# A change to a kernel

A Trainium2 kernel in Tile for eight cores. Each change is traced through the code before it is run; then its result is given, and at the end why.

## The inputs

From the reference program:

~~~python
kernel_name = 'mk_macaron_d1_jaxref_r8_930874'
~~~

The reference program's inputs, by name, type and shape, before any split over the cores:

~~~text
L0_attn_x: bfloat16 [32, 256, 128]
L0_attn_W_qkv: bfloat16 [128, 384]
L0_attn_W_out: bfloat16 [128, 128]
L0_ffn_router_w: bfloat16 [8, 128]
L0_ffn_w1: bfloat16 [128, 1536]
L0_ffn_w2: bfloat16 [1536, 128]
~~~

## The kernel

This version passes the check below.

~~~python
import numpy as np
import concourse.bass as bass
from concourse import mybir
F16 = mybir.dt.float16
BF = mybir.dt.bfloat16
F32 = mybir.dt.float32
ALU = mybir.AluOpType
AF = mybir.ActivationFunctionType
NB = 4
T = 256
WIDTHS = [128] * 4 + [256] * 4
CHUNK_EXPERT = [e for e in range(8) for _ in range(WIDTHS[e] // 128)]
NCH = len(CHUNK_EXPERT)
SUM_SCALE = 1.0 / T
H_SCALE = 0.5
Y_SCALE = 0.5 / H_SCALE ** 2
def input_shard_spec():
    return {"L0_attn_x": (("core_a", "core_b", "hbm"), None, None)}
def _bf16(a):
    import ml_dtypes
    return np.asarray(a, np.float32).astype(ml_dtypes.bfloat16)
def _const_bf():
    ident = np.eye(128)
    center = np.eye(128) - 1.0 / 128
    ones = np.full((128, 2), 1.0 / 128)
    return _bf16(np.concatenate([ident, center, ones], 1))
def _const_f16():
    ident = np.eye(128, dtype=np.float32)
    inv = 1.0 / 500000.0 ** (np.arange(0, 8, 2, dtype=np.float32) / 8)
    t = 2 * np.arange(128)[:, None] + np.arange(2)[None, :]
    ang = t.astype(np.float32)[:, :, None] * inv[None, None, :]
    ang = np.tile(np.concatenate([ang, ang], -1), (1, 1, 16))
    cos, sin = np.cos(ang), np.sin(ang) * np.tile(np.repeat([-1.0, 1.0], 4), 16)
    sc = 8 ** -0.5
    cs = np.concatenate([cos * sc, cos, sin * sc, sin], -1).reshape(128, 1024)
    c = np.arange(128)
    blk = (c[:, None] // 8 == c[None, :] // 8) * SUM_SCALE
    return np.concatenate([ident, ident / Y_SCALE, cs, blk, blk], 1).astype(np.float16)
def kernel(tc, ins, outs):
    nc = tc.nc
    x, out = ins["L0_attn_x"], outs[0]
    with (
        tc.sbuf_pool(name="const", bufs=1) as cp,
        tc.sbuf_pool(name="work", bufs=1) as wp,
        tc.sbuf_pool(name="keep", bufs=1) as kp,
        tc.psum_pool(name="ph", bufs=2) as ph,
        tc.psum_pool(name="pt", bufs=2) as pt,
        tc.psum_pool(name="pm", bufs=1) as pm,
    ):
        nc.scalar.preload_act_table_set("natural_log_exp_and_others")
        w1 = cp.tile([128, 1536], BF, name="w1")
        nc.scalar.dma_start(out=w1[:, 0:512], in_=ins["L0_ffn_w1"][:, 0:512])
        nc.scalar.dma_start(out=w1[:, 512:1536], in_=ins["L0_ffn_w1"][:, 512:1536])
        cb = cp.tile([128, 258], BF, name="cb")
        nc.sync.dma_start(out=cb[:], in_=nc.inline_tensor(_const_bf(), name="ctab_bf")[:, :])
        identb, center, onesb = cb[:, 0:128], cb[:, 128:256], cb[:, 256:257]
        x_sb = kp.tile([128, NB, 2, 128], BF, name="x_sb")
        xv = x[:, :, :].rearrange("b (p n) d -> p b n d", n=2)
        nc.sync.dma_start(out=x_sb[:, 0:2], in_=xv[:, 0:2])
        rw = cp.tile([8, 128], BF, name="rw")
        nc.sync.dma_start(out=rw[:], in_=ins["L0_ffn_router_w"][:, :])
        const = cp.tile([128, 1536], F16, name="const")
        cdram = nc.inline_tensor(_const_f16(), name="ctab")
        nc.sync.dma_start(out=const[:, 0:256], in_=cdram[:, 0:256])
        nc.sync.dma_start(out=x_sb[:, 2:4], in_=xv[:, 2:4])
        ident, identy = const[:, 0:128], const[:, 128:256]
        cs = const[:, 256:1280].rearrange("p (n c) -> p n c", n=2)
        kvmask = const[:, 1280:1536]
        w2 = cp.tile([128, NCH, 128], BF, name="w2")
        nc.scalar.dma_start(out=w2[:], in_=ins["L0_ffn_w2"].rearrange("(c p) d -> p c d", p=128))
        wqkv = cp.tile([128, 384], BF, name="wqkv")
        nc.sync.dma_start(out=wqkv[:], in_=ins["L0_attn_W_qkv"][:, :])
        nc.sync.dma_start(out=const[:, 256:1536], in_=cdram[:, 256:1536])
        wout = cp.tile([128, 128], BF, name="wout")
        nc.sync.dma_start(out=wout[:], in_=ins["L0_attn_W_out"][:, :])
        eps = cp.tile([128, 1], F32, name="eps")
        nc.gpsimd.memset(eps[:], 1e-5)
        zero = cp.tile([128, 512], BF, name="zero")
        nc.vector.memset(zero[:], 0.0)
        warm = pt.tile([128, 512], F32, name="warm", tag="ye")
        for i in range(7):
            nc.tensor.matmul(warm[:], lhsT=zero[:, 0:128], rhs=zero[:], start=True, stop=True)
        xT0 = kp.tile([128, 2, 4, 128], F16, name="xT0")
        w1c = cp.tile([128, 1536], F16, name="w1c")
        def transpose_x(grp):
            tp = pm.tile([128, 4, 128], BF, name=f"tp{grp}", tag="m0")
            for n in range(4):
                nc.tensor.transpose(tp[:, n], x_sb[:, 2 * grp + n // 2, n % 2], identb)
            nc.vector.tensor_copy(xT0[:, grp], tp[:])
        def center_w1(k, eng):
            wps = ph.tile([128, 512], F32, name=f"wps{k}", tag="h") if k < 2 else pt.tile([128, 512], F32, name=f"wps{k}", tag="ye")
            nc.tensor.matmul(wps[:], lhsT=center, rhs=w1[:, k * 512:(k + 1) * 512], start=True, stop=True)
            dst = w1c[:, k * 512:(k + 1) * 512]
            if eng is nc.scalar:
                nc.scalar.activation(dst, wps[:], AF.Copy)
            else:
                eng.tensor_copy(dst, wps[:])
        transpose_x(0)
        center_w1(0, nc.scalar)
        center_w1(1, nc.vector)
        center_w1(2, nc.scalar)
        def router_weights():
            rst = wp.tile([8, 6], F32, name="rst")
            rmv = wp.tile([8, 2], F32, name="rmv")
            nc.vector.bn_stats(rst[:], rw[:])
            nc.vector.bn_aggr(rmv[:], rst[:])
            rwc = wp.tile([8, 128], F32, name="rwc")
            nc.vector.tensor_scalar(rwc[:], rw[:], rmv[:, 0:1], None, ALU.subtract)
            rwh = wp.tile([8, 2, 128], F16, name="rwh")
            nc.vector.tensor_copy(rwh[:, 0], rwc[:])
            nc.vector.tensor_tensor(rwh[:, 1], rwc[:], rwh[:, 0], ALU.subtract)
            rwt_ps = pm.tile([128, 2, 8], F16, name="rwt_ps", tag="m0")
            for i in range(2):
                nc.tensor.transpose(rwt_ps[:, i], rwh[:, i], ident[0:8, 0:8])
            nc.vector.tensor_copy(rwt[:], rwt_ps[:])
        wall = cp.tile([128, 384], F16, name="wall")
        qkv = [kp.tile([128, 2, 512], F16, name=f"qkv{b}") for b in range(NB)]
        for b in range(NB):
            nc.gpsimd.memset(qkv[b][:, :, 384:512], 1.0)
        def setup_attn():
            wps = pm.tile([128, 384], F32, name="wqps", tag="m0")
            nc.tensor.matmul(wps[:], lhsT=center, rhs=wqkv[:], start=True, stop=True)
            nc.scalar.activation(wall[:], wps[:], AF.Copy)
        def stream_tag(b):
            return f"m{b % 3}"
        def stats(xT, nt, xc, st, name):
            nc.tensor.matmul(xc, lhsT=center, rhs=xT.rearrange("p n t -> p (n t)"), start=True, stop=True)
            sq = wp.tile([128, nt, 128], BF, name=f"sq{name}", tag=f"sq_{name}", bufs=1)
            nc.scalar.activation(sq[:].rearrange("p n t -> p (n t)"), xc, AF.Square)
            yield
            for i in range(nt):
                nc.tensor.matmul(st[:, i:i + 1], lhsT=sq[:, i], rhs=onesb, start=True, stop=True)
            lv = wp.tile([128, nt], F32, name=f"lv{name}", tag=f"lv_{name}", bufs=1)
            nc.scalar.activation(lv[:], st, AF.Ln, bias=eps[:])
            rs = wp.tile([128, nt], F32, name=f"rs{name}", tag=f"rs_{name}", bufs=1)
            nc.scalar.activation(rs[:], lv[:], AF.Exp, scale=-0.5)
            yield
            return lv, rs
        def router(xT, nt, c, name, tag=None):
            w = nt * 128
            if nt == 2:
                ps = pm.tile([128, w + 9 * nt], F32, name=f"xc{name}", tag=tag)
                xc, st, lg = ps[:, 0:w], ps[:, w:w + nt], ps[:, w + nt:]
            else:
                ps = pm.tile([128, w], F32, name=f"xc{name}", tag="m2")
                ps2 = pm.tile([128, 9 * nt], F32, name=f"lg{name}", tag="m1")
                xc, st, lg = ps[:], ps2[:, 0:nt], ps2[:, nt:]
            lg = lg.rearrange("p (n e) -> p n e", e=8)
            lv, rs = yield from stats(xT, nt, xc, st, name)
            for i in range(nt):
                nc.tensor.matmul(lg[:, i], lhsT=xT[:, i], rhs=rwt[:, 0], start=True, stop=False)
                nc.tensor.matmul(lg[:, i], lhsT=xT[:, i], rhs=rwt[:, 1], start=False, stop=True)
            z = wp.tile([128, nt, 16], F32, name=f"z{name}", tag=f"z_{name}", bufs=1)
            nc.vector.tensor_copy(z[:, :, 0:8], lg)
            for i in range(nt):
                nc.vector.max(z[:, i, 8:16], z[:, i, 0:8])
            mask = wp.tile([128, nt, 8], F32, name=f"mask{name}", tag=f"mask_{name}", bufs=1)
            nc.vector.tensor_tensor(mask[:], z[:, :, 0:8], z[:, :, 9:10].to_broadcast([128, nt, 8]), ALU.is_ge)
            p = wp.tile([128, nt, 10], F32, name=f"p{name}", tag=f"p_{name}", bufs=1)
            nc.vector.tensor_tensor(p[:], z[:, :, 0:10], rs[:, :, None].to_broadcast([128, nt, 10]), ALU.mult)
            nc.scalar.activation(p[:], p[:], AF.Exp, scale=-1.0)
            nc.scalar.activation(rs[:], lv[:], AF.Exp, scale=-1.0)
            yield
            nc.vector.tensor_scalar(p[:], p[:], 1e30, 1.0, ALU.min, ALU.add)
            nc.vector.reciprocal(p[:], p[:])
            den = wp.tile([128, nt], F32, name=f"den{name}", tag=f"den_{name}", bufs=1)
            nc.vector.scalar_tensor_tensor(den[:], p[:, :, 8], 1e-20, p[:, :, 9], ALU.add, ALU.add)
            nc.vector.reciprocal(den[:], den[:])
            nc.vector.tensor_tensor(den[:], den[:], rs[:], ALU.mult)
            nc.vector.tensor_tensor(mask[:], p[:, :, 0:8], mask[:], ALU.mult)
            nc.vector.tensor_tensor(c, mask[:], den[:, :, None].to_broadcast([128, nt, 8]), ALU.mult)
            yield
        def hidden(xT, g, units, pool_units, name):
            xin = xT.rearrange("p n t -> p (n t)")
            for k in units:
                h = ph.tile([128, 2, T], F32, name=f"h{name}{k}", tag="h")
                for i in range(2):
                    c = 2 * k + i
                    nc.tensor.matmul(h[:, i], lhsT=w1c[:, c * 128:(c + 1) * 128], rhs=xin, start=True, stop=True)
                r = wp.tile([128, 2, T], F16, name=f"r{name}{k}", tag=f"r_{name}", bufs=4)
                nc.scalar.activation(r[:], h[:], AF.Relu, scale=H_SCALE)
                eng = nc.gpsimd if k in pool_units else nc.vector
                eng.tensor_tensor(g[:, 2 * k:2 * k + 2], r[:], r[:], ALU.mult)
                yield
        def make_diag(c, t, half, name, eng):
            dg = wp.tile([128, 4, 128], F16, name=f"dg{name}{t}{half}", tag=f"dg_{name}", bufs=1)
            eng.tensor_tensor(dg[:], ident[:, None, :].to_broadcast([128, 4, 128]),
                              c[:, t, half * 4:half * 4 + 4, None].to_broadcast([128, 4, 128]), ALU.mult)
            return dg
        def experts(g, c, t, half, name, diag=None):
            ye = pt.tile([128, 4, 128], F32, name=f"ye{name}{t}{half}", tag="ye")
            for k in ((0, 1, 2, 3) if half == 0 else range(4, NCH)):
                e = CHUNK_EXPERT[k]
                nc.tensor.matmul(ye[:, e % 4], lhsT=g[:, k, t * 128:(t + 1) * 128], rhs=w2[:, k],
                                 start=(k == 0 or CHUNK_EXPERT[k - 1] != e), stop=(k == NCH - 1 or CHUNK_EXPERT[k + 1] != e))
            pe = wp.tile([128, 4, 128], F16, name=f"pe{name}{t}{half}", tag=f"pe_{name}", bufs=4 if c is None else 3)
            if c is None and half == 0:
                nc.vector.tensor_copy(pe[:], ye[:])
            elif c is None or diag is not None:
                nc.scalar.activation(pe[:], ye[:], AF.Copy)
            else:
                nc.vector.tensor_tensor(pe[:], ye[:], c[:, t, half * 4:half * 4 + 4, None].to_broadcast([128, 4, 128]), ALU.mult)
            return pe
        def experts_early(g, b, pes):
            for half in range(2):
                for t in range(2):
                    pes[t, half] = experts(g, None, t, half, f"c{b}")
                    yield
        def weigh(pe, c, t, half):
            for e in range(4):
                nc.vector.tensor_scalar(pe[:, e], pe[:, e], c[:, t, half * 4 + e:half * 4 + e + 1], None, ALU.mult)
        def attn(xT, x2, name):
            tag = stream_tag(int(name))
            ps = pm.tile([128, 258], F32, name=f"xcb{name}", tag=tag)
            _, rs = yield from stats(xT, 2, ps[:, 0:256], ps[:, 256:258], f"b{name}")
            qv = qkv[int(name)]
            for n in range(2):
                qkps = pm.tile([128, 384], F32, name=f"qkps{name}{n}", tag=tag)
                nc.tensor.matmul(qkps[:], lhsT=xT[:, n], rhs=wall[:], start=True, stop=True)
                nc.scalar.activation(qv[:, n, 0:384], qkps[:], AF.Copy, scale=rs[:, n:n + 1])
            yield
            qk = wp.tile([128, 2, 256], F16, name=f"qk{name}", tag=f"qk_{name}", bufs=1)
            rot = wp.tile([128, 2, 256], F16, name=f"rot{name}", tag=f"rot_{name}", bufs=1)
            nc.vector.tensor_tensor(qk[:], qv[:, :, 0:256], cs[:, :, 0:256], ALU.mult)
            src, sn, dst = (a.rearrange("p n (h s j) -> p n h s j", s=2, j=4) for a in (qv[:, :, 0:256], cs[:, :, 256:512], rot[:]))
            for i in range(2):
                nc.vector.tensor_tensor(dst[:, :, :, i], src[:, :, :, 1 - i], sn[:, :, :, i], ALU.mult)
            nc.vector.tensor_tensor(qk[:], qk[:], rot[:], ALU.add)
            yield
            ex = wp.tile([128, 2, 256], F16, name=f"ex{name}", tag=f"ex_{name}", bufs=1)
            nc.vector.tensor_scalar(ex[:], qk[:], 0.0, None, ALU.min)
            nc.scalar.activation(ex[:], ex[:], AF.Exp)
            nc.vector.tensor_scalar(qk[:], qk[:], 0.0, None, ALU.max)
            yield
            f = wp.tile([128, 2, 256], F16, name=f"f{name}", tag=f"f_{name}", bufs=1)
            nc.vector.tensor_tensor(f[:], qk[:], ex[:], ALU.add)
            yield
            kq = pm.tile([128, 512], F32, name=f"kq{name}", tag=tag)
            kv, qtp = kq[:, 0:256], kq[:, 256:512].rearrange("p (n t) -> p n t", n=2)
            for n in range(2):
                nc.tensor.matmul(kv, lhsT=f[:, n, 128:256], rhs=qv[:, n, 256:512], start=(n == 0), stop=(n == 1))
            for n in range(2):
                nc.tensor.matmul(qtp[:, n], lhsT=f[:, n, 0:128], rhs=ident, start=True, stop=True)
            kvm = wp.tile([128, 256], F16, name=f"kvm{name}", tag=f"kvm_{name}", bufs=1)
            nc.vector.tensor_tensor(kvm[:], kv, kvmask, ALU.mult)
            qt = wp.tile([128, 256], F16, name=f"qt{name}", tag=f"qt_{name}", bufs=1)
            nc.scalar.activation(qt[:], kq[:, 256:512], AF.Copy)
            yield
            nd = pm.tile([128, 2, 256], F32, name=f"nd{name}", tag=tag)
            nc.tensor.matmul(nd[:, 1], lhsT=kvm[:, 128:256], rhs=qt[:], start=True, stop=True)
            nc.tensor.matmul(nd[:, 0], lhsT=kvm[:, 0:128], rhs=qt[:], start=True, stop=True)
            rec = wp.tile([128, 256], F32, name=f"rec{name}", tag=f"rec_{name}", bufs=1)
            nc.scalar.activation(rec[:], nd[:, 1], AF.Ln)
            nc.scalar.activation(rec[:], rec[:], AF.Exp, scale=-1.0)
            ot = wp.tile([128, 256], F16, name=f"ot{name}", tag=f"ot_{name}", bufs=1)
            nc.vector.scalar_tensor_tensor(ot[:], rec[:], 1e6 / SUM_SCALE, nd[:, 0], ALU.min, ALU.mult)
            yield
            ap = pm.tile([128, 2, 128], F32, name=f"ap{name}", tag=tag)
            nc.tensor.matmul(ap[:], lhsT=ident, rhs=xT, start=True, stop=False)
            nc.tensor.matmul(ap[:], lhsT=wout[:], rhs=ot[:], start=False, stop=True)
            nc.scalar.activation(x2, ap[:], AF.Copy)
            yield
        def ffn1(g, c, xT, x1, name, by_act):
            dg = {th: make_diag(c, *th, f"a{name}", nc.gpsimd) for th in by_act}
            y = pt.tile([128, 2, 128], F32, name=f"ya{name}", tag="y", bufs=1)
            nc.tensor.matmul(y[:], lhsT=identy, rhs=xT, start=True, stop=False)
            for half in range(2):
                for t in range(2):
                    d = dg.get((t, half))
                    pe = experts(g, c, t, half, f"a{name}", d)
                    for e in range(4):
                        nc.tensor.matmul(y[:, t], lhsT=pe[:, e], rhs=ident if d is None else d[:, e],
                                         start=False, stop=(half + e == 4 and t == 1))
                    yield
            nc.scalar.activation(x1, y[:], AF.Copy, scale=Y_SCALE)
            yield
        PARTS = {b: ((0,), (1,)) if b == NB - 1 else ((0, 1),) for b in range(NB)}
        every = [kp.tile([128, 8, 2, 128], BF, name=f"every{b}") for b in range(NB)]
        recv = {}
        def ffn2(g, c, x2, b, by_act, pes, cc):
            dg = {th: make_diag(c, *th, f"c{b}", nc.gpsimd) for th in by_act}
            for part in PARTS[b]:
                n0, n = part[0], len(part)
                y = pt.tile([128, n, 128], F32, name=f"yc{b}{n0}", tag="y", bufs=1)
                for t in part:
                    nc.tensor.matmul(y[:, t - n0], lhsT=x2[:, t], rhs=identy, start=(t == n0), stop=False)
                for half in range(2):
                    for t in part:
                        d = dg.get((t, half))
                        if pes:
                            pe = pes[t, half]
                            weigh(pe, c, t, half)
                        else:
                            pe = experts(g, c, t, half, f"c{b}", d)
                        for e in range(4):
                            nc.tensor.matmul(y[:, t - n0], lhsT=ident if d is None else d[:, e], rhs=pe[:, e],
                                             start=False, stop=(half + e == 4 and t == part[-1]))
                        yield
                mine = kp.tile([128, n, 128], BF, name=f"mine{b}{n0}")
                nc.scalar.activation(mine[:], y[:], AF.Copy, scale=Y_SCALE)
                dst = every[b][:, :, n0:n0 + n].rearrange("p r n d -> p r (n d)")
                cc.remote_dma_broadcast_einops(dst, mine[:].rearrange("p n d -> p (n d)"), remote_sem=recv[b, n0], repeat="R p f -> S p R f")
                cc.wait_inc(recv[b, n0], 16, acquire=[dst])
            nc.sync.dma_start(out=out.rearrange("(r b) (p n) d -> b p r n d", b=NB, n=2)[b], in_=every[b][:])
            yield
        def run(tasks):
            done, step = set(), dict.fromkeys(tasks, 0)
            while len(done) < len(tasks):
                ready = [k for k, t in tasks.items() if k not in done and all(d in done for d in t[4])]
                k = min(ready, key=lambda k: tasks[k][2] + (tasks[k][3] - tasks[k][2]) * step[k] / tasks[k][1])
                step[k] += 1
                if next(tasks[k][0], "end") == "end":
                    done.add(k)
        def tiles(name):
            return [kp.tile([128, 2, 128], F16, name=f"{name}{b}") for b in range(NB)]
        x1, x2 = tiles("x1_"), tiles("x2_")
        g1 = [kp.tile([128, NCH, T], F16, name=f"g1_{b}") for b in range(NB)]
        g2 = [kp.tile([128, NCH, T], F16, name=f"g2_{b}") for b in range(NB)]
        c1 = [kp.tile([128, 4, 8], F16, name=f"c1_{g}") for g in range(2)]
        c2 = [kp.tile([128, 2, 8], F32 if b == 3 else F16, name=f"c2_{b}") for b in range(NB)]
        def x0(b):
            return xT0[:, b // 2, 2 * (b % 2):2 * (b % 2) + 2]
        def once(f, *args):
            f(*args)
            yield
        tasks = {}
        def add(name, gen, steps, start, end, *after):
            tasks[name] = (gen, steps, start, end, after)
        rwt = cp.tile([128, 2, 8], F16, name="rwt")
        add("rw", once(router_weights), 1, 7.1, 7.1)
        add("xT", once(transpose_x, 1), 1, 10, 10)
        add("setup", once(setup_attn), 1, 14, 14)
        add("R10", router(xT0[:, 0], 4, c1[0][:], "a0"), 5, 6.4, 11)
        add("R11", router(xT0[:, 1], 4, c1[1][:], "a1"), 5, 12, 16, "xT")
        H1_PLAN = ((6.5, 10), (10, 13), (14, 20), (20, 27))
        for b in range(NB):
            at = 17.5 + 6 * b
            add(f"H1{b}", hidden(x0(b), g1[b], range(6), (2, 4) if b == 0 else (0, 2, 4), f"a{b}"), 7, *H1_PLAN[b],
                *(() if b < 2 else ("xT",)))
            c = c1[b // 2][:, 2 * (b % 2):2 * (b % 2) + 2]
            add(f"T1{b}", ffn1(g1[b], c, x0(b), x1[b][:], f"{b}", ((1, 1),) if b else ()), 6, at - 5, at - 0.5, f"H1{b}", f"R1{b // 2}")
            add(f"AT{b}", attn(x1[b][:], x2[b][:], f"{b}"), 11, at, at, f"T1{b}", "setup")
            add(f"R2{b}", router(x2[b][:], 2, c2[b][:], f"c{b}", stream_tag(b)), 5, at, at, f"AT{b}", "R11")
            add(f"H2{b}", hidden(x2[b][:], g2[b], range(6), (0, 2, 4) if b < 3 else (0, 2), f"c{b}"), 7, at + 13, at + 18, f"AT{b}")
        sends = [(b, p[0]) for b in range(NB) for p in PARTS[b]]
        with tc.collective(replica_groups=[list(range(8))], shared_outs=[e[:] for e in every], sems=len(sends)) as cc:
            pes = {}
            add("E3", experts_early(g2[3], 3, pes), 4, 52, 54, "H23")
            recv.update(zip(sends, cc.sems))
            for b in range(NB):
                at = 17.5 + 6 * b
                add(f"T2{b}", ffn2(g2[b], c2[b][:], x2[b][:], b, ((1, 1),) if b < 3 else (), pes if b == 3 else None, cc), 6, at + 18.5, at + 22.5, f"R2{b}", f"H2{b}", *(("E3",) if b == 3 else ()))
            run(tasks)
~~~

## The check

Each version is built for the chip and then run in the instruction-level simulator with its race detector on. The run must end, and the outputs must be finite and agree with the reference within bounds. A version can fail by a data race, a semaphore race, a deadlock, NaN or inf, wrong values, a read of memory that it has not written, or a refusal by the build. The simulator fills memory that was never written with NaN and refuses most reads of bytes that still belong to an earlier tile. Tile gives a tile its slot at its first write; tiles of one tag take their slots in the order in which the code first writes them, while other ready work may be reordered; a deadlock over slots is found when the kernel is built.

## Change 1, to the kernel above

~~~diff
--- before.py
+++ after.py
@@ -14,6 +14,36 @@
 SUM_SCALE = 1.0 / T
 H_SCALE = 0.5
 Y_SCALE = 0.5 / H_SCALE ** 2
+ORDER = """
+    Y100 R10 H101 H100 xT H101 xT H100 H101 H104 setup H104 H100 H132 H132 R10 H104 H103 R10 T1010 R10 H132 R10 H105
+    R10 R10 H103 R10 T1000 R10 R10 H105 H103 H125 R11 R10 H125 H105 H102 R11 H102 H111 H125 R11 R11 H102 H110 R11 R11
+    R11 R11 R10 H111 R11 R11 R10 R10 R11 H113 H111 R10 R10 R11 R10 H110 R11 R10 H113 R10 R10 H115 R10 H110 R11 R10 R11
+    H133 H115 T1010 H133 T1000 H114 T1011 T1011 setup R11 H113 H114 T1000 R11 T1010 T1001 T1011 T1001 H114 R11 R11 R11
+    H112 R11 T1001 H115 H131 R11 T1100 H112 T1001 T1100 T1011 H131 T1101 H135 H112 F100 T1110 H135 H131 H130 AT0 T1110
+    T1101 H133 H130 H134 H135 AT0 H120 T1101 AT0 Y110 T1111 T1111 AT0 H134 T1100 AT0 AT0 H120 H130 H121 T1110 AT0
+    T1101 T1111 H122 H134 AT0 H121 T1300 T1111 AT0 T1300 H123 T1310 T1310 F110 AT0 H122 T1301 AT0 AT0 T1310 AT1 H122
+    T1311 Y130 T1300 AT1 AT0 T1311 H123 T1301 T1310 H120 T1311 AT1 AT0 H124 H123 T1301 AT1 AT0 AT0 T1311 H121 F130 AT0
+    AT1 AT1 H124 AT3 Y120 AT3 T1211 H124 T1200 AT1 T1210 T1200 AT3 AT1 AT3 T1210 AT1 AT0 T1200 AT3 T1201 AT1 AT1 AT0
+    T1211 AT0 AT0 T1201 T1210 T1211 AT0 AT1 T1201 AT1 AT0 T1211 AT0 AT1 F120 AT1 AT0 AT1 AT2 AT3 AT2 AT1 AT3 AT2 AT1
+    AT2 AT3 AT2 AT2 AT1 AT1 AT3 AT2 AT0 AT3 AT1 AT3 AT2 AT0 AT3 AT1 AT3 AT2 H203 R20 AT3 AT1 H200 AT2 H203 R20 Y200
+    AT3 AT2 R20 H201 H203 AT3 R20 AT2 H200 R20 R20 AT3 H201 AT2 H200 H204 R20 R20 AT1 AT2 H205 R20 AT2 H204 AT1 AT3
+    H201 AT3 R20 H205 AT1 AT3 H202 R20 AT3 H204 R20 H205 AT2 AT3 T2000 R20 R20 T2010 AT3 R20 AT1 AT2 AT3 R20 R20 H212
+    R20 H202 AT2 R20 AT3 AT2 H212 R21 R20 AT2 H202 H210 AT3 AT2 T2000 R21 H210 H211 AT2 H212 R21 T2001 T2000 R21 AT3
+    T2010 T2011 AT2 H211 H235 R21 R21 H210 T2011 T2001 AT2 H235 H233 R21 AT2 R21 R23 T2001 R23 T2010 H211 H232 H233
+    T2001 T2011 R21 H232 H233 H230 H235 AT2 F200 H234 R21 H230 Y210 R21 T2110 F200 H232 R23 R23 R23 H231 R21 R23 H234
+    R23 R23 R23 H231 H214 H234 H230 R23 H214 T2311 H231 R23 R21 R21 H215 AT2 R21 H213 T2311 H214 R22 R22 R21 H215 R21
+    R21 T2300 R21 R22 R22 R21 R22 H220 H213 R22 T2300 T2100 R23 H220 H223 R22 H215 R22 T2301 R23 H213 R22 H220 H223
+    R23 H222 T2110 R22 T2301 H221 R22 R23 T2100 H223 R22 R22 T2101 H222 R22 R23 R22 T2100 R23 R22 H222 H225 R22 R22
+    R23 H221 R22 R23 T2111 R22 R23 T2101 H225 T2100 H221 T2311 T2110 T2300 T2101 T2310 T2111 T2301 H224 T2210 T2310
+    T2111 H224 T2210 H225 T2310 F210 T2200 T2210 Y231 H224 T2310 T2200 F210 T2311 T2211 T2201 F231 Y220 T2211 T2201
+    F231 T2200 T2210 T2211 T2201 T2211 F220 F220 Y230 T2300 T2301 F230 F230
+""".split()
+POOL_SQUARES = """
+    H102 H110 H111 H115 H120 H121 H130 H132 H133 H134 H200 H201 H202 H210 H211 H220 H221 H222 H225 H230 H232 H235
+""".split()
+ACT_HALVES = """
+    T1001 T1011 T1101 T1111 T1211 T1310 T1311 T2001 T2100 T2210 T2211
+""".split()
 def input_shard_spec():
     return {"L0_attn_x": (("core_a", "core_b", "hbm"), None, None)}
 def _bf16(a):
@@ -86,7 +116,9 @@
             tp = pm.tile([128, 4, 128], BF, name=f"tp{grp}", tag="m0")
             for n in range(4):
                 nc.tensor.transpose(tp[:, n], x_sb[:, 2 * grp + n // 2, n % 2], identb)
+            yield
             nc.vector.tensor_copy(xT0[:, grp], tp[:])
+            yield
         def center_w1(k, eng):
             wps = ph.tile([128, 512], F32, name=f"wps{k}", tag="h") if k < 2 else pt.tile([128, 512], F32, name=f"wps{k}", tag="ye")
             nc.tensor.matmul(wps[:], lhsT=center, rhs=w1[:, k * 512:(k + 1) * 512], start=True, stop=True)
@@ -95,7 +127,7 @@
                 nc.scalar.activation(dst, wps[:], AF.Copy)
             else:
                 eng.tensor_copy(dst, wps[:])
-        transpose_x(0)
+        list(transpose_x(0))
         center_w1(0, nc.scalar)
         center_w1(1, nc.vector)
         center_w1(2, nc.scalar)
@@ -120,19 +152,23 @@
         def setup_attn():
             wps = pm.tile([128, 384], F32, name="wqps", tag="m0")
             nc.tensor.matmul(wps[:], lhsT=center, rhs=wqkv[:], start=True, stop=True)
+            yield
             nc.scalar.activation(wall[:], wps[:], AF.Copy)
+            yield
         def stream_tag(b):
             return f"m{b % 3}"
-        def stats(xT, nt, xc, st, name):
-            nc.tensor.matmul(xc, lhsT=center, rhs=xT.rearrange("p n t -> p (n t)"), start=True, stop=True)
-            sq = wp.tile([128, nt, 128], BF, name=f"sq{name}", tag=f"sq_{name}", bufs=1)
+        def squares(xT, nt, xc, name):
+            sq = wp.tile([128, nt, 128], BF, name=f"sq{name}")
             nc.scalar.activation(sq[:].rearrange("p n t -> p (n t)"), xc, AF.Square)
-            yield
+            return sq
+        def stats(sq, nt, st, name):
             for i in range(nt):
                 nc.tensor.matmul(st[:, i:i + 1], lhsT=sq[:, i], rhs=onesb, start=True, stop=True)
-            lv = wp.tile([128, nt], F32, name=f"lv{name}", tag=f"lv_{name}", bufs=1)
+            yield
+            lv = wp.tile([128, nt], F32, name=f"lv{name}")
             nc.scalar.activation(lv[:], st, AF.Ln, bias=eps[:])
-            rs = wp.tile([128, nt], F32, name=f"rs{name}", tag=f"rs_{name}", bufs=1)
+            yield
+            rs = wp.tile([128, nt], F32, name=f"rs{name}")
             nc.scalar.activation(rs[:], lv[:], AF.Exp, scale=-0.5)
             yield
             return lv, rs
@@ -146,91 +182,122 @@
                 ps2 = pm.tile([128, 9 * nt], F32, name=f"lg{name}", tag="m1")
                 xc, st, lg = ps[:], ps2[:, 0:nt], ps2[:, nt:]
             lg = lg.rearrange("p (n e) -> p n e", e=8)
-            lv, rs = yield from stats(xT, nt, xc, st, name)
+            nc.tensor.matmul(xc, lhsT=center, rhs=xT.rearrange("p n t -> p (n t)"), start=True, stop=True)
+            yield
             for i in range(nt):
                 nc.tensor.matmul(lg[:, i], lhsT=xT[:, i], rhs=rwt[:, 0], start=True, stop=False)
                 nc.tensor.matmul(lg[:, i], lhsT=xT[:, i], rhs=rwt[:, 1], start=False, stop=True)
-            z = wp.tile([128, nt, 16], F32, name=f"z{name}", tag=f"z_{name}", bufs=1)
+            yield
+            sq = squares(xT, nt, xc, name)
+            yield
+            z = wp.tile([128, nt, 16], F32, name=f"z{name}")
             nc.vector.tensor_copy(z[:, :, 0:8], lg)
+            yield
             for i in range(nt):
                 nc.vector.max(z[:, i, 8:16], z[:, i, 0:8])
-            mask = wp.tile([128, nt, 8], F32, name=f"mask{name}", tag=f"mask_{name}", bufs=1)
+                yield
+            mask = wp.tile([128, nt, 8], F32, name=f"mask{name}")
             nc.vector.tensor_tensor(mask[:], z[:, :, 0:8], z[:, :, 9:10].to_broadcast([128, nt, 8]), ALU.is_ge)
-            p = wp.tile([128, nt, 10], F32, name=f"p{name}", tag=f"p_{name}", bufs=1)
+            yield
+            lv, rs = yield from stats(sq, nt, st, name)
+            p = wp.tile([128, nt, 10], F32, name=f"p{name}")
             nc.vector.tensor_tensor(p[:], z[:, :, 0:10], rs[:, :, None].to_broadcast([128, nt, 10]), ALU.mult)
+            yield
             nc.scalar.activation(p[:], p[:], AF.Exp, scale=-1.0)
+            yield
             nc.scalar.activation(rs[:], lv[:], AF.Exp, scale=-1.0)
             yield
             nc.vector.tensor_scalar(p[:], p[:], 1e30, 1.0, ALU.min, ALU.add)
+            yield
             nc.vector.reciprocal(p[:], p[:])
-            den = wp.tile([128, nt], F32, name=f"den{name}", tag=f"den_{name}", bufs=1)
+            yield
+            den = wp.tile([128, nt], F32, name=f"den{name}")
             nc.vector.scalar_tensor_tensor(den[:], p[:, :, 8], 1e-20, p[:, :, 9], ALU.add, ALU.add)
+            yield
+            nc.vector.tensor_tensor(mask[:], p[:, :, 0:8], mask[:], ALU.mult)
+            yield
             nc.vector.reciprocal(den[:], den[:])
+            yield
             nc.vector.tensor_tensor(den[:], den[:], rs[:], ALU.mult)
-            nc.vector.tensor_tensor(mask[:], p[:, :, 0:8], mask[:], ALU.mult)
+            yield
             nc.vector.tensor_tensor(c, mask[:], den[:, :, None].to_broadcast([128, nt, 8]), ALU.mult)
             yield
-        def hidden(xT, g, units, pool_units, name):
-            xin = xT.rearrange("p n t -> p (n t)")
-            for k in units:
-                h = ph.tile([128, 2, T], F32, name=f"h{name}{k}", tag="h")
-                for i in range(2):
-                    c = 2 * k + i
-                    nc.tensor.matmul(h[:, i], lhsT=w1c[:, c * 128:(c + 1) * 128], rhs=xin, start=True, stop=True)
-                r = wp.tile([128, 2, T], F16, name=f"r{name}{k}", tag=f"r_{name}", bufs=4)
-                nc.scalar.activation(r[:], h[:], AF.Relu, scale=H_SCALE)
-                eng = nc.gpsimd if k in pool_units else nc.vector
-                eng.tensor_tensor(g[:, 2 * k:2 * k + 2], r[:], r[:], ALU.mult)
-                yield
-        def make_diag(c, t, half, name, eng):
-            dg = wp.tile([128, 4, 128], F16, name=f"dg{name}{t}{half}", tag=f"dg_{name}", bufs=1)
-            eng.tensor_tensor(dg[:], ident[:, None, :].to_broadcast([128, 4, 128]),
-                              c[:, t, half * 4:half * 4 + 4, None].to_broadcast([128, 4, 128]), ALU.mult)
-            return dg
-        def experts(g, c, t, half, name, diag=None):
-            ye = pt.tile([128, 4, 128], F32, name=f"ye{name}{t}{half}", tag="ye")
+        def hidden(xT, g, k, pool, tag):
+            h = ph.tile([128, 2, T], F32, name=f"h{tag}{k}", tag="h")
+            for i in range(2):
+                c = 2 * k + i
+                nc.tensor.matmul(h[:, i], lhsT=w1c[:, c * 128:(c + 1) * 128], rhs=xT.rearrange("p n t -> p (n t)"), start=True, stop=True)
+            yield
+            r = wp.tile([128, 2, T], F16, name=f"r{tag}{k}", tag=f"r_{tag}", bufs=4)
+            nc.scalar.activation(r[:], h[:], AF.Relu, scale=H_SCALE)
+            yield
+            eng = nc.gpsimd if pool else nc.vector
+            eng.tensor_tensor(g[:, 2 * k:2 * k + 2], r[:], r[:], ALU.mult)
+            yield
+        def combine_half(y, g, c, t, half, final, by_act, late, ffn, tag):
+            cc = c[:, t, half * 4:half * 4 + 4]
+            diag = ident
+            if by_act:
+                dg = wp.tile([128, 4, 128], F16, name=f"dg{tag}{t}{half}", tag=f"dg{tag}{t}{half}")
+                nc.gpsimd.tensor_tensor(dg[:], ident[:, None, :].to_broadcast([128, 4, 128]), cc[:, :, None].to_broadcast([128, 4, 128]), ALU.mult)
+                yield
+            ye = pt.tile([128, 4, 128], F32, name=f"ye{tag}{t}{half}", tag="ye")
             for k in ((0, 1, 2, 3) if half == 0 else range(4, NCH)):
                 e = CHUNK_EXPERT[k]
                 nc.tensor.matmul(ye[:, e % 4], lhsT=g[:, k, t * 128:(t + 1) * 128], rhs=w2[:, k],
                                  start=(k == 0 or CHUNK_EXPERT[k - 1] != e), stop=(k == NCH - 1 or CHUNK_EXPERT[k + 1] != e))
-            pe = wp.tile([128, 4, 128], F16, name=f"pe{name}{t}{half}", tag=f"pe_{name}", bufs=4 if c is None else 3)
-            if c is None and half == 0:
+            yield
+            pe = wp.tile([128, 4, 128], F16, name=f"pe{tag}{t}{half}", tag=f"pe_{tag}", bufs=4 if late else 3)
+            if by_act or (late and half):
+                nc.scalar.activation(pe[:], ye[:], AF.Copy)
+            elif late:
                 nc.vector.tensor_copy(pe[:], ye[:])
-            elif c is None or diag is not None:
-                nc.scalar.activation(pe[:], ye[:], AF.Copy)
             else:
-                nc.vector.tensor_tensor(pe[:], ye[:], c[:, t, half * 4:half * 4 + 4, None].to_broadcast([128, 4, 128]), ALU.mult)
-            return pe
-        def experts_early(g, b, pes):
-            for half in range(2):
-                for t in range(2):
-                    pes[t, half] = experts(g, None, t, half, f"c{b}")
-                    yield
-        def weigh(pe, c, t, half):
+                nc.vector.tensor_tensor(pe[:], ye[:], cc[:, :, None].to_broadcast([128, 4, 128]), ALU.mult)
+            yield
+            if late:
+                for e in range(4):
+                    if half:
+                        nc.scalar.activation(pe[:, e], pe[:, e], AF.Copy, scale=cc[:, e:e + 1])
+                    else:
+                        nc.vector.tensor_scalar(pe[:, e], pe[:, e], cc[:, e:e + 1], None, ALU.mult)
+                yield
             for e in range(4):
-                nc.vector.tensor_scalar(pe[:, e], pe[:, e], c[:, t, half * 4 + e:half * 4 + e + 1], None, ALU.mult)
+                diag = dg[:, e] if by_act else ident
+                lhsT, rhs = (pe[:, e], diag) if ffn == 1 else (diag, pe[:, e])
+                nc.tensor.matmul(y[0][:, t], lhsT=lhsT, rhs=rhs, start=False, stop=(final and e == 3))
+            yield
         def attn(xT, x2, name):
             tag = stream_tag(int(name))
             ps = pm.tile([128, 258], F32, name=f"xcb{name}", tag=tag)
-            _, rs = yield from stats(xT, 2, ps[:, 0:256], ps[:, 256:258], f"b{name}")
+            nc.tensor.matmul(ps[:, 0:256], lhsT=center, rhs=xT.rearrange("p n t -> p (n t)"), start=True, stop=True)
+            yield
+            sq = squares(xT, 2, ps[:, 0:256], f"b{name}")
+            yield
+            _, rs = yield from stats(sq, 2, ps[:, 256:258], f"b{name}")
             qv = qkv[int(name)]
             for n in range(2):
                 qkps = pm.tile([128, 384], F32, name=f"qkps{name}{n}", tag=tag)
                 nc.tensor.matmul(qkps[:], lhsT=xT[:, n], rhs=wall[:], start=True, stop=True)
+                yield
                 nc.scalar.activation(qv[:, n, 0:384], qkps[:], AF.Copy, scale=rs[:, n:n + 1])
-            yield
+                yield
             qk = wp.tile([128, 2, 256], F16, name=f"qk{name}", tag=f"qk_{name}", bufs=1)
             rot = wp.tile([128, 2, 256], F16, name=f"rot{name}", tag=f"rot_{name}", bufs=1)
             nc.vector.tensor_tensor(qk[:], qv[:, :, 0:256], cs[:, :, 0:256], ALU.mult)
+            yield
             src, sn, dst = (a.rearrange("p n (h s j) -> p n h s j", s=2, j=4) for a in (qv[:, :, 0:256], cs[:, :, 256:512], rot[:]))
             for i in range(2):
                 nc.vector.tensor_tensor(dst[:, :, :, i], src[:, :, :, 1 - i], sn[:, :, :, i], ALU.mult)
+                yield
             nc.vector.tensor_tensor(qk[:], qk[:], rot[:], ALU.add)
             yield
             ex = wp.tile([128, 2, 256], F16, name=f"ex{name}", tag=f"ex_{name}", bufs=1)
             nc.vector.tensor_scalar(ex[:], qk[:], 0.0, None, ALU.min)
+            yield
+            nc.vector.tensor_scalar(qk[:], qk[:], 0.0, None, ALU.max)
+            yield
             nc.scalar.activation(ex[:], ex[:], AF.Exp)
-            nc.vector.tensor_scalar(qk[:], qk[:], 0.0, None, ALU.max)
             yield
             f = wp.tile([128, 2, 256], F16, name=f"f{name}", tag=f"f_{name}", bufs=1)
             nc.vector.tensor_tensor(f[:], qk[:], ex[:], ALU.add)
@@ -239,115 +306,98 @@
             kv, qtp = kq[:, 0:256], kq[:, 256:512].rearrange("p (n t) -> p n t", n=2)
             for n in range(2):
                 nc.tensor.matmul(kv, lhsT=f[:, n, 128:256], rhs=qv[:, n, 256:512], start=(n == 0), stop=(n == 1))
+            yield
             for n in range(2):
                 nc.tensor.matmul(qtp[:, n], lhsT=f[:, n, 0:128], rhs=ident, start=True, stop=True)
+            yield
             kvm = wp.tile([128, 256], F16, name=f"kvm{name}", tag=f"kvm_{name}", bufs=1)
             nc.vector.tensor_tensor(kvm[:], kv, kvmask, ALU.mult)
+            yield
             qt = wp.tile([128, 256], F16, name=f"qt{name}", tag=f"qt_{name}", bufs=1)
             nc.scalar.activation(qt[:], kq[:, 256:512], AF.Copy)
             yield
             nd = pm.tile([128, 2, 256], F32, name=f"nd{name}", tag=tag)
             nc.tensor.matmul(nd[:, 1], lhsT=kvm[:, 128:256], rhs=qt[:], start=True, stop=True)
             nc.tensor.matmul(nd[:, 0], lhsT=kvm[:, 0:128], rhs=qt[:], start=True, stop=True)
+            yield
             rec = wp.tile([128, 256], F32, name=f"rec{name}", tag=f"rec_{name}", bufs=1)
             nc.scalar.activation(rec[:], nd[:, 1], AF.Ln)
+            yield
             nc.scalar.activation(rec[:], rec[:], AF.Exp, scale=-1.0)
+            yield
             ot = wp.tile([128, 256], F16, name=f"ot{name}", tag=f"ot_{name}", bufs=1)
             nc.vector.scalar_tensor_tensor(ot[:], rec[:], 1e6 / SUM_SCALE, nd[:, 0], ALU.min, ALU.mult)
             yield
             ap = pm.tile([128, 2, 128], F32, name=f"ap{name}", tag=tag)
             nc.tensor.matmul(ap[:], lhsT=ident, rhs=xT, start=True, stop=False)
             nc.tensor.matmul(ap[:], lhsT=wout[:], rhs=ot[:], start=False, stop=True)
+            yield
             nc.scalar.activation(x2, ap[:], AF.Copy)
             yield
-        def ffn1(g, c, xT, x1, name, by_act):
-            dg = {th: make_diag(c, *th, f"a{name}", nc.gpsimd) for th in by_act}
-            y = pt.tile([128, 2, 128], F32, name=f"ya{name}", tag="y", bufs=1)
-            nc.tensor.matmul(y[:], lhsT=identy, rhs=xT, start=True, stop=False)
-            for half in range(2):
-                for t in range(2):
-                    d = dg.get((t, half))
-                    pe = experts(g, c, t, half, f"a{name}", d)
-                    for e in range(4):
-                        nc.tensor.matmul(y[:, t], lhsT=pe[:, e], rhs=ident if d is None else d[:, e],
-                                         start=False, stop=(half + e == 4 and t == 1))
-                    yield
-            nc.scalar.activation(x1, y[:], AF.Copy, scale=Y_SCALE)
+        def start1(y, xT, b):
+            y.append(pt.tile([128, 2, 128], F32, name=f"ya{b}", tag="y", bufs=1))
+            nc.tensor.matmul(y[0][:], lhsT=identy, rhs=xT, start=True, stop=False)
+            yield
+        def end1(y, x1):
+            nc.scalar.activation(x1, y[0][:], AF.Copy, scale=Y_SCALE)
             yield
         PARTS = {b: ((0,), (1,)) if b == NB - 1 else ((0, 1),) for b in range(NB)}
         every = [kp.tile([128, 8, 2, 128], BF, name=f"every{b}") for b in range(NB)]
         recv = {}
-        def ffn2(g, c, x2, b, by_act, pes, cc):
-            dg = {th: make_diag(c, *th, f"c{b}", nc.gpsimd) for th in by_act}
-            for part in PARTS[b]:
-                n0, n = part[0], len(part)
-                y = pt.tile([128, n, 128], F32, name=f"yc{b}{n0}", tag="y", bufs=1)
-                for t in part:
-                    nc.tensor.matmul(y[:, t - n0], lhsT=x2[:, t], rhs=identy, start=(t == n0), stop=False)
-                for half in range(2):
-                    for t in part:
-                        d = dg.get((t, half))
-                        if pes:
-                            pe = pes[t, half]
-                            weigh(pe, c, t, half)
-                        else:
-                            pe = experts(g, c, t, half, f"c{b}", d)
-                        for e in range(4):
-                            nc.tensor.matmul(y[:, t - n0], lhsT=ident if d is None else d[:, e], rhs=pe[:, e],
-                                             start=False, stop=(half + e == 4 and t == part[-1]))
-                        yield
-                mine = kp.tile([128, n, 128], BF, name=f"mine{b}{n0}")
-                nc.scalar.activation(mine[:], y[:], AF.Copy, scale=Y_SCALE)
-                dst = every[b][:, :, n0:n0 + n].rearrange("p r n d -> p r (n d)")
-                cc.remote_dma_broadcast_einops(dst, mine[:].rearrange("p n d -> p (n d)"), remote_sem=recv[b, n0], repeat="R p f -> S p R f")
-                cc.wait_inc(recv[b, n0], 16, acquire=[dst])
-            nc.sync.dma_start(out=out.rearrange("(r b) (p n) d -> b p r n d", b=NB, n=2)[b], in_=every[b][:])
-            yield
-        def run(tasks):
-            done, step = set(), dict.fromkeys(tasks, 0)
-            while len(done) < len(tasks):
-                ready = [k for k, t in tasks.items() if k not in done and all(d in done for d in t[4])]
-                k = min(ready, key=lambda k: tasks[k][2] + (tasks[k][3] - tasks[k][2]) * step[k] / tasks[k][1])
-                step[k] += 1
-                if next(tasks[k][0], "end") == "end":
-                    done.add(k)
+        def start2(y, x2, b, part):
+            y.append(pt.tile([128, 2, 128], F32, name=f"yc{b}{part[0]}", tag="y", bufs=1))
+            for t in part:
+                nc.tensor.matmul(y[0][:, t], lhsT=x2[:, t], rhs=identy, start=(t == part[0]), stop=False)
+            yield
+        def end2(y, b, part, cc):
+            n0, n = part[0], len(part)
+            mine = kp.tile([128, n, 128], BF, name=f"mine{b}{n0}")
+            nc.scalar.activation(mine[:], y[0][:, n0:n0 + n], AF.Copy, scale=Y_SCALE)
+            yield
+            dst = every[b][:, :, n0:n0 + n].rearrange("p r n d -> p r (n d)")
+            cc.remote_dma_broadcast_einops(dst, mine[:].rearrange("p n d -> p (n d)"), remote_sem=recv[b, n0], repeat="R p f -> S p R f")
+            cc.wait_inc(recv[b, n0], 16, acquire=[dst])
+            if part == PARTS[b][-1]:
+                nc.sync.dma_start(out=out.rearrange("(r b) (p n) d -> b p r n d", b=NB, n=2)[b], in_=every[b][:])
+            yield
         def tiles(name):
             return [kp.tile([128, 2, 128], F16, name=f"{name}{b}") for b in range(NB)]
         x1, x2 = tiles("x1_"), tiles("x2_")
         g1 = [kp.tile([128, NCH, T], F16, name=f"g1_{b}") for b in range(NB)]
-        g2 = [kp.tile([128, NCH, T], F16, name=f"g2_{b}") for b in range(NB)]
+        g2 = g1
         c1 = [kp.tile([128, 4, 8], F16, name=f"c1_{g}") for g in range(2)]
         c2 = [kp.tile([128, 2, 8], F32 if b == 3 else F16, name=f"c2_{b}") for b in range(NB)]
         def x0(b):
             return xT0[:, b // 2, 2 * (b % 2):2 * (b % 2) + 2]
-        def once(f, *args):
-            f(*args)
-            yield
-        tasks = {}
-        def add(name, gen, steps, start, end, *after):
-            tasks[name] = (gen, steps, start, end, after)
         rwt = cp.tile([128, 2, 8], F16, name="rwt")
-        add("rw", once(router_weights), 1, 7.1, 7.1)
-        add("xT", once(transpose_x, 1), 1, 10, 10)
-        add("setup", once(setup_attn), 1, 14, 14)
-        add("R10", router(xT0[:, 0], 4, c1[0][:], "a0"), 5, 6.4, 11)
-        add("R11", router(xT0[:, 1], 4, c1[1][:], "a1"), 5, 12, 16, "xT")
-        H1_PLAN = ((6.5, 10), (10, 13), (14, 20), (20, 27))
-        for b in range(NB):
-            at = 17.5 + 6 * b
-            add(f"H1{b}", hidden(x0(b), g1[b], range(6), (2, 4) if b == 0 else (0, 2, 4), f"a{b}"), 7, *H1_PLAN[b],
-                *(() if b < 2 else ("xT",)))
-            c = c1[b // 2][:, 2 * (b % 2):2 * (b % 2) + 2]
-            add(f"T1{b}", ffn1(g1[b], c, x0(b), x1[b][:], f"{b}", ((1, 1),) if b else ()), 6, at - 5, at - 0.5, f"H1{b}", f"R1{b // 2}")
-            add(f"AT{b}", attn(x1[b][:], x2[b][:], f"{b}"), 11, at, at, f"T1{b}", "setup")
-            add(f"R2{b}", router(x2[b][:], 2, c2[b][:], f"c{b}", stream_tag(b)), 5, at, at, f"AT{b}", "R11")
-            add(f"H2{b}", hidden(x2[b][:], g2[b], range(6), (0, 2, 4) if b < 3 else (0, 2), f"c{b}"), 7, at + 13, at + 18, f"AT{b}")
+        router_weights()
+        tasks = {
+            "xT": transpose_x(1), "setup": setup_attn(),
+            "R10": router(xT0[:, 0], 4, c1[0][:], "a0"), "R11": router(xT0[:, 1], 4, c1[1][:], "a1"),
+        }
         sends = [(b, p[0]) for b in range(NB) for p in PARTS[b]]
-        with tc.collective(replica_groups=[list(range(8))], shared_outs=[e[:] for e in every], sems=len(sends)) as cc:
-            pes = {}
-            add("E3", experts_early(g2[3], 3, pes), 4, 52, 54, "H23")
+        engines = {mybir.EngineType.PE, mybir.EngineType.Activation, mybir.EngineType.DVE}
+        with (
+            tc.collective(replica_groups=[list(range(8))], shared_outs=[e[:] for e in every], sems=len(sends)) as cc,
+            tc.manual_schedule(engines=engines),
+        ):
             recv.update(zip(sends, cc.sems))
             for b in range(NB):
-                at = 17.5 + 6 * b
-                add(f"T2{b}", ffn2(g2[b], c2[b][:], x2[b][:], b, ((1, 1),) if b < 3 else (), pes if b == 3 else None, cc), 6, at + 18.5, at + 22.5, f"R2{b}", f"H2{b}", *(("E3",) if b == 3 else ()))
-            run(tasks)
+                tasks[f"AT{b}"] = attn(x1[b][:], x2[b][:], f"{b}")
+                tasks[f"R2{b}"] = router(x2[b][:], 2, c2[b][:], f"c{b}", stream_tag(b))
+                for ffn, xT, g in ((1, x0(b), g1[b]), (2, x2[b][:], g2[b])):
+                    for k in range(6):
+                        t = f"H{ffn}{b}{k}"
+                        tasks[t] = hidden(xT, g, k, t in POOL_SQUARES, f"{ffn}{b}")
+                    c = c1[b // 2][:, 2 * (b % 2):2 * (b % 2) + 2] if ffn == 1 else c2[b][:]
+                    for part in ((0, 1),) if ffn == 1 else PARTS[b]:
+                        y, p = [], f"{ffn}{b}{part[0]}"
+                        tasks["Y" + p] = start1(y, xT, b) if ffn == 1 else start2(y, xT, b, part)
+                        tasks["F" + p] = end1(y, x1[b][:]) if ffn == 1 else end2(y, b, part, cc)
+                        for half in range(2):
+                            for n in part:
+                                t = f"T{ffn}{b}{n}{half}"
+                                tasks[t] = combine_half(y, g, c, n, half, half == 1 and n == part[-1], t in ACT_HALVES,
+                                                        ffn == 2 and b == NB - 1, ffn, f"{ffn}{b}")
+            for t in ORDER:
+                next(tasks[t])
~~~

### Trace

1. Hunks in order.
 - `ORDER`, `POOL_SQUARES` and `ACT_HALVES` are added: a fixed list of task steps plus two sets of engine choices.
 - `transpose_x` and `setup_attn` become generators (tag `m0`); `transpose_x(0)` is drained by `list(...)`.
 - `stats` splits into `squares` and `stats`; the small work tiles lose their explicit tags and take per-name ones.
 - `router` gains a `yield` after each instruction and issues the logits before the statistics (tags `m1`, `m2`, or the stream tag).
 - `hidden` becomes one task per unit (tag `h`, two slots).
 - `experts`, `weigh`, `make_diag` and `experts_early` become `combine_half` (tags `ye`, `pe_*`, `dg*`).
 - `ffn1` and `ffn2` become `start1`/`end1` and `start2`/`end2` (tag `y`, one slot). The output DMA moves into `end2` under `if part == PARTS[b][-1]`.
 - `g2 = g1` halves the g buffers.
 - `run` is replaced by `for t in ORDER: next(tasks[t])` under `tc.manual_schedule` for PE, Activation and DVE.

2. `transpose_x(0)`: `list` runs both parts, so `xT0[:, 0]` is filled before `center_w1` and R10. `router_weights()` now runs before the loop and fills `rwt` before any router reads it. Tag `m0` is then written by tp0, rwt_ps, tp1, wqps and AT0 in turn. ORDER has `xT ... xT` before `setup`, and the second `setup` (the read of wqps) before the first `AT0`. That chain never needs a slot whose reader comes later.

3. Does R11 take `m1` or `m2` before R10 has let go? R10 with nt=4 has 22 steps: 1 xc matmul, 2 logits, 3 squares, 4 copy of z, 5 to 8 max, 9 mask, 10 st matmuls, 11 Ln. By the end of the second ORDER line's `R10 R10` pairs ten steps have passed, and `R11 R10` puts step 11 directly after R11's first step. R11's first step takes only `m2`, whose last read is R10's step 3. R11's second step takes `m1` and comes after step 11, the last read of R10's `ps2`. The tags are free in time.

4. Are gate values ready for the halves? T1010 step 1 needs chunks 0 to 3, which are H100 and H101; both have their three entries before it. T1010 step 2 reads c1[0]. The third ORDER line holds eleven more R10 entries, making 22, before `H133 H115 T1010`. The gates are written first.

5. For the last block, R23 with nt=2 has 20 steps. Its entries up to `R22 R23 T2101` count to 20. The third entry of T2311, the scaling by `cc[:, e:e + 1]`, comes later at `H221 T2311`. c2[3] is F32, so the per-partition scale is an fp32 operand on ScalarE or VectorE, and the ScalarE page allows a `[128,1]` scale.

6. `g2 = g1`: does H2 overwrite chunks that T1 still reads? H203 first appears after AT0 is well along, and AT0 reads x1[0], which F100 writes after all T10xx steps. For b=3, H235 follows AT3, which follows F130. The dependence through x1 orders reads before writes, and Tile tracks the same buffer as well.

7. Tag `y` has one slot. In ORDER, F210's first entry (the read of y) precedes `Y231`; F231's first entry precedes `Y220`; F220's entries precede `Y230`. Each owner is read before the next is written. With part (1,), `start2` writes only `y[0][:, 1]` and `end2` reads only `y[0][:, 1:2]`, so no unwritten half of y is read. T2310's fourth entry follows `Y231`, and T2311's fourth, with `stop`, comes next.

8. The output DMA for b=3. `PARTS[3]` is `((0,), (1,))`, so `PARTS[3][-1]` is `(1,)`. Before the change, `ffn2` looped over part 0, then part 1, and issued the output DMA after both waits. Now it is issued inside the second step of whichever task carries part (1,), that is F231. Which of F230 and F231 comes first in ORDER? The tail reads `F210 T2311 T2211 T2201 F231 Y220 T2211 T2201 F231 T2200 ... F220 F220 Y230 T2300 T2301 F230 F230`.

9. Following the second F231: `dst = every[3][:, :, 1:2]`, the broadcast is sent, and `cc.wait_inc(recv[3, 1], 16, acquire=[dst])` acquires the n=1 half only. Then `part == PARTS[b][-1]` holds, and `nc.sync.dma_start(out=..., in_=every[b][:])` reads all of every[3], [128, 8, 2, 128], the n=0 half included.

10. Who writes every[3][:, :, 0] before that read? Only the broadcast in `end2` with part (0,), which is F230's second step, the very last entry of ORDER. `Y230`, which starts its accumulator, also follows. F230 fails the `part == PARTS[b][-1]` test, so no later DMA refreshes `out`. Could DMA delay save it? Tile records the read ahead of the later write, so it has nothing to make the read wait for; the part-0 semaphore is waited on after the read in program order. `every` is a `kp` tile with its own name, so nothing else fills those bytes. The read meets 128 x 8 x 128 bf16 values never written.

11. Remaining places. The peers' part-0 writes into the same bytes could also be unordered with this read. Whether the collective's ready signals hold them back lies in unseen lines, and any such race would be met after the read. For b=0 to 2 the single part (0, 1) makes the send and the output DMA correct. The diag halves use a tag per half, each written once.

12. Weighing. Slots, gates and shared g close. The DMA of every[3] in F231 is certain on every schedule: it fetches a half that F230 sends only later. The forecast is a read of unwritten memory. The same event would otherwise show as NaN in `out` rows of batch 3, and less likely as a race with the peers' writes.

Verdict before the run: it reads memory that it has not written, or goes out of bounds (chance of passing: 4 in 100).

### Result

The version read memory that it had not written, or went out of bounds.

~~~text
concourse.bass_interp.WorkerFailure: Worker process crashed during simulation: 1 (exit code 1), 2 (exit code 1), 3 (exit code 1), 4 (exit code 1), 5 (exit code 1), 6 (exit code 1), 7 (exit code 1), 8 (exit code 1)
Worker 1 raised RuntimeError: Attempt to read data for sbuf tensor every3_173 (id: 26) accessed memory that's partially uninitialized
(The other workers' errors are in this exception's `raised`, and on stderr.)
~~~

## Trying a fix

Steps 8 to 10 found this fault: `every3_173` is `every[3]`, and "partially uninitialized" is its n=0 half, read by the DMA in F231 before F230 sends it. `PARTS[3]` has to list its parts in ORDER's sequence, so that `PARTS[b][-1]` names the later one.

~~~diff
--- before.py
+++ after.py
@@ -342,5 +342,5 @@
             nc.scalar.activation(x1, y[0][:], AF.Copy, scale=Y_SCALE)
             yield
-        PARTS = {b: ((0,), (1,)) if b == NB - 1 else ((0, 1),) for b in range(NB)}
+        PARTS = {b: ((1,), (0,)) if b == NB - 1 else ((0, 1),) for b in range(NB)}
         every = [kp.tile([128, 8, 2, 128], BF, name=f"every{b}") for b in range(NB)]
         recv = {}
~~~

`PARTS[3][-1]` becomes `(0,)`, so F230's second entry, the last of ORDER, issues the DMA after both `wait_inc` calls have acquired their halves. Task names, tile halves, start and stop flags are unchanged; only the pairing of the last two semaphores swaps, now in order of use. Tile tracks both acquired halves. The remaining risk is a fault in values or an end-of-kernel race that the crash hid; the four entries of T2300 and T2301 count out. Chance of passing: 90 in 100.

The patched version passed the check.

The run confirms the cure: once `PARTS[3]` names its parts in ORDER's sequence, the DMA follows both sends and acquires, and no other fault shows. The patched version was not run on a chip. It adds no wait beyond the missing one; the DMA gives up only its early issue, before part 0 is sent. The swapped semaphore pairing was not tested alone. The printed lines show no second place: `PARTS[0]` to `PARTS[2]` hold one part each.

## Why change 1 failed

The rule is in the code: the task whose test issues the DMA of the whole buffer must run after every other part's send and acquire. Here `wait_inc` executes no wait; it makes later accesses of the acquired bytes wait, so an acquire declared after the DMA cannot hold it. Before the change, `ffn2` issued the DMA after its loop over both parts. By the code, a chip would be harmed: `out` for batch 3 would take part-0 bytes that this core has not waited for, and no later DMA rewrites them.

The trace in hindsight. Steps 8 to 10 decided it. The counts hold: 22 R10 steps, eleven of them in the third ORDER line, 20 R23 steps up to `R22 R23 T2101`, and a missing half of 128 x 8 x 128 values.

Step 10's "the part-0 semaphore is waited on after the read" holds, but not at F230's `wait_inc`, which only declares the count: no later read of that slice exists in the failing version, so the count is waited for only at the end of the kernel. The conclusion stands.

Step 1 overstates that `router` yields after each instruction: its logit matmuls share one step, and so do its statistics matmuls, as step 3 counts them. Nothing turned on it.

Step 11 left a possible race with the peers' part-0 writes to unseen lines. The result does not settle it in the failing version, whose run ended at the read. The patched version acquires that slice before the DMA, so the early read is gone.

To carry over. When a loop over parts is split into tasks run from a fixed list, and one task's "last part" test triggers a read of the whole buffer, check in the list that this task's triggering step comes after every other part's send and acquire.
